# Layer 3: new per-chunk split of edge columns between the indirect-DMA gather and the TensorE one-hot gather

A Trainium2 kernel in raw Bass, reviewed for correctness before it was run.

## The reference

~~~python
import numpy as np
import jax
import jax.numpy as jnp
def _softmax(x, axis=-1):
    return jax.nn.softmax(x, axis=axis)
def _gelu(x):
    return jax.nn.gelu(x, approximate=True)
def _silu(x):
    return jax.nn.silu(x)
def _sigmoid(x):
    return jax.nn.sigmoid(x)
def _layernorm(x, axis=-1, eps=1e-05):
    m = jnp.mean(x, axis=axis, keepdims=True)
    v = jnp.var(x, axis=axis, keepdims=True)
    return (x - m) / jnp.sqrt(v + eps)
def _scatter_add(tgt, idx, src, axis=0):
    return tgt.at[idx].add(src)
def _segment_sum(src, seg, n):
    return jax.ops.segment_sum(src, seg, n)
kernel_name = 'mk_gnn_preln_d4_gnn_r8_3b8757'
def setup_inputs(seed: int=0):
    np.random.seed(seed)
    _w = jnp.asarray
    def _rec_inputs():
        import jax
        import jax.numpy as jnp
        _gk = jax.random.key(seed)
        x = -0.0005121 + 1.001 * jax.random.normal(jax.random.fold_in(_gk, 1), (12500, 32), jnp.float32)
        src = jax.random.randint(jax.random.fold_in(_gk, 2), (400000,), 0, 12500, jnp.int32)
        dst = jax.random.randint(jax.random.fold_in(_gk, 3), (400000,), 0, 12500, jnp.int32)
        _o = jnp.argsort(dst, stable=True)
        src = src[_o]
        dst = dst[_o]
        edge_attr_3 = 0.000549083 + 1.00031 * jax.random.normal(jax.random.fold_in(_gk, 12), (400000, 3), jnp.float32)
        edge_attr_32 = jax.random.uniform(jax.random.fold_in(_gk, 13), (400000, 32), jnp.float32, 0.0, 1)
        edge_attr_5 = -0.000325185 + 1.00005 * jax.random.normal(jax.random.fold_in(_gk, 14), (400000, 5), jnp.float32)
        edge_weight1 = 0.000452788 + 0.999756 * jax.random.normal(jax.random.fold_in(_gk, 16), (400000, 1), jnp.float32)
        return (x, src, dst, edge_attr_3, edge_attr_32, edge_attr_5, edge_weight1)
    x, src, dst, edge_attr_3, edge_attr_32, edge_attr_5, edge_weight1 = _rec_inputs()
    def _L0_gnn_setup():
        import jax, jax.numpy as jnp
        import numpy as np
        N_NODES = 12500
        N_EDGES = 200000
        D_FEAT = 32
        key = jax.random.key(seed)
        k1, k2, k3, k4 = jax.random.split(key, 4)
        rel = jax.random.normal(k1, (N_NODES, D_FEAT), dtype=jnp.float32)
        pattern = jax.random.uniform(k2, (N_EDGES, D_FEAT), dtype=jnp.float32)
        src = jax.random.randint(k3, (N_EDGES,), 0, N_NODES, dtype=jnp.int64)
        dst = jax.random.randint(k4, (N_EDGES,), 0, N_NODES, dtype=jnp.int64)
        return {'rel': rel, 'pattern': pattern, 'src': src, 'dst': dst}
    _L0_gnn_all = _L0_gnn_setup()
    _L0_gnn_in = {k: v for k, v in _L0_gnn_all.items() if k in ()}
    del _L0_gnn_all
    def _L1_gnn_setup():
        import jax, jax.numpy as jnp
        import numpy as np
        N = 12500
        E = 200000
        D = 32
        key = jax.random.key(seed)
        k_x, k_e, kq, kk, kv, ko = jax.random.split(key, 6)
        s = 1.0 / np.sqrt(D).astype(np.float32)
        x = jax.random.normal(k_x, (N, D), dtype=jnp.float32)
        edge_index = jax.random.randint(k_e, (2, E), 0, N, dtype=jnp.int64)
        Wq = jax.random.normal(kq, (D, D), dtype=jnp.float32) * s
        Wk = jax.random.normal(kk, (D, D), dtype=jnp.float32) * s
        Wv = jax.random.normal(kv, (D, D), dtype=jnp.float32) * s
        Wo = jax.random.normal(ko, (D, D), dtype=jnp.float32) * s
        return {'x': x, 'edge_index': edge_index, 'Wq': Wq, 'Wk': Wk, 'Wv': Wv, 'Wo': Wo}
    _L1_gnn_all = _L1_gnn_setup()
    _L1_gnn_in = {k: v for k, v in _L1_gnn_all.items() if k in ('Wq', 'Wk', 'Wv', 'Wo')}
    del _L1_gnn_all
    def _L2_gnn_setup():
        import jax, jax.numpy as jnp
        import numpy as np
        import math
        N_NODES = 12500
        N_EDGES = 200000
        IN_DIM = 32
        OUT_DIM = 32
        key = jax.random.key(seed)
        k1, k2, k3, k4 = jax.random.split(key, 4)
        X = jax.random.normal(k1, (N_NODES, IN_DIM), dtype=jnp.float32)
        src_idx = jax.random.randint(k2, (N_EDGES,), 0, N_NODES, dtype=jnp.int64)
        dst_idx = jax.random.randint(k3, (N_EDGES,), 0, N_NODES, dtype=jnp.int64)
        stdv = 1.0 / math.sqrt(OUT_DIM)
        W = jax.random.uniform(k4, (IN_DIM, OUT_DIM), dtype=jnp.float32, minval=-stdv, maxval=stdv)
        return {'X': X, 'W': W, 'src_idx': src_idx, 'dst_idx': dst_idx}
    _L2_gnn_all = _L2_gnn_setup()
    _L2_gnn_in = {k: v for k, v in _L2_gnn_all.items() if k in ('W',)}
    del _L2_gnn_all
    def _L3_gnn_setup():
        import jax, jax.numpy as jnp
        import numpy as np
        import math
        M = 8
        COMBOS = [(0, 0, 0), (0, 1, 1), (1, 0, 1), (1, 1, 0), (1, 1, 1), (2, 1, 1)]
        def _cg_coeff(j1, m1, j2, m2, j3, m3):
            if m3 != m1 + m2:
                return 0.0
            f = math.factorial
            vmin = max(0, j2 - j3 - m1, j1 + m2 - j3)
            vmax = min(j1 + j2 - j3, j1 - m1, j2 + m2)
            pref = (2 * j3 + 1) * f(j3 + j1 - j2) * f(j3 - j1 + j2) * f(j1 + j2 - j3) / f(j1 + j2 + j3 + 1)
            pref *= f(j3 + m3) * f(j3 - m3) * f(j1 - m1) * f(j1 + m1) * f(j2 - m2) * f(j2 + m2)
            s = 0.0
            for v in range(vmin, vmax + 1):
                s += (-1) ** v / (f(v) * f(j1 + j2 - j3 - v) * f(j1 - m1 - v) * f(j2 + m2 - v) * f(j3 - j2 + m1 + v) * f(j3 - j1 - m2 + v))
            return math.sqrt(pref) * s
        def _su2_cg(l1, l2, l3):
            C = np.zeros((2 * l1 + 1, 2 * l2 + 1, 2 * l3 + 1), dtype=np.complex128)
            for m1 in range(-l1, l1 + 1):
                for m2 in range(-l2, l2 + 1):
                    m3 = m1 + m2
                    if -l3 <= m3 <= l3:
                        C[m1 + l1, m2 + l2, m3 + l3] = _cg_coeff(l1, m1, l2, m2, l3, m3)
            return C
        def _qmat(l):
            q = np.zeros((2 * l + 1, 2 * l + 1), dtype=np.complex128)
            for m in range(-l, 0):
                q[l + m, l + abs(m)] = 1 / np.sqrt(2)
                q[l + m, l - abs(m)] = -1j / np.sqrt(2)
            q[l, l] = 1.0
            for m in range(1, l + 1):
                q[l + m, l + abs(m)] = (-1) ** m / np.sqrt(2)
                q[l + m, l - abs(m)] = 1j * (-1) ** m / np.sqrt(2)
            return (-1j) ** l * q
        def _so3_cg(l1, l2, l3):
            C = np.einsum('ij,kl,mn,ikn->jlm', _qmat(l1), _qmat(l2), np.conj(_qmat(l3)).T, _su2_cg(l1, l2, l3))
            assert np.abs(C.imag).max() < 1e-06
            C = C.real
            return C / np.linalg.norm(C)
        CG = {c: jnp.asarray(_so3_cg(*c), dtype=jnp.float32) for c in COMBOS}
        N, E = (12500, 200000)
        ks = jax.random.split(jax.random.key(seed), 6)
        return {'node_irreps': jax.random.normal(ks[0], (N, 4 * M), jnp.float32), 'edge_index': jax.random.randint(ks[1], (2, E), 0, N, dtype=jnp.int32), 'sh0': jax.random.normal(ks[2], (E, 1), jnp.float32), 'sh1': jax.random.normal(ks[3], (E, 3), jnp.float32), 'sh2': jax.random.normal(ks[4], (E, 5), jnp.float32), 'W': jax.random.normal(ks[5], (len(COMBOS), M, M), jnp.float32)}
    _L3_gnn_all = _L3_gnn_setup()
    _L3_gnn_in = {k: v for k, v in _L3_gnn_all.items() if k in ('W',)}
    del _L3_gnn_all
    return {'x': x, 'src': src, 'dst': dst, 'edge_attr_3': edge_attr_3, 'edge_attr_32': edge_attr_32, 'edge_attr_5': edge_attr_5, 'edge_weight1': edge_weight1, 'L1_gnn_Wq': _L1_gnn_in['Wq'], 'L1_gnn_Wk': _L1_gnn_in['Wk'], 'L1_gnn_Wv': _L1_gnn_in['Wv'], 'L1_gnn_Wo': _L1_gnn_in['Wo'], 'L2_gnn_W': _L2_gnn_in['W'], 'L3_gnn_W': _L3_gnn_in['W']}
def reference(x, src, dst, edge_attr_3, edge_attr_32, edge_attr_5, edge_weight1, L1_gnn_Wq, L1_gnn_Wk, L1_gnn_Wv, L1_gnn_Wo, L2_gnn_W, L3_gnn_W):
    import jax
    import jax.numpy as jnp
    def _L0_gnn_ref(rel, pattern, src, dst):
        import jax, jax.numpy as jnp
        import numpy as np
        N_NODES = 12500
        N_EDGES = 200000
        D_FEAT = 32
        msg = rel[src] * pattern
        sums = jax.ops.segment_sum(msg, dst, num_segments=N_NODES)
        deg = jax.ops.segment_sum(jnp.ones((msg.shape[0],), msg.dtype), dst, num_segments=N_NODES)
        h_N = sums / jnp.maximum(deg, 1.0)[:, None]
        return h_N + rel
    def _L1_gnn_ref(x, edge_index, Wq, Wk, Wv, Wo):
        import jax, jax.numpy as jnp
        import numpy as np
        N = 12500
        E = 200000
        D = 32
        sender, receiver = (edge_index[0], edge_index[1])
        n = x.shape[0]
        scale = x.shape[1] ** (-0.5)
        Q = x @ Wq
        K = x @ Wk
        V = x @ Wv
        scores = jnp.sum(Q[receiver] * K[sender], axis=1) * scale
        smax = jax.ops.segment_max(scores, receiver, num_segments=n)
        alpha = jnp.exp(scores - smax[receiver])
        Z = jax.ops.segment_sum(alpha, receiver, num_segments=n)
        alpha = alpha / (Z[receiver] + 1e-06)
        out = jax.ops.segment_sum(alpha[:, None] * V[sender], receiver, num_segments=n)
        return x + out @ Wo
    def _L2_gnn_ref(X, W, src_idx, dst_idx):
        import jax, jax.numpy as jnp
        import numpy as np
        import math
        N_NODES = 12500
        N_EDGES = 200000
        IN_DIM = 32
        OUT_DIM = 32
        agg = jax.ops.segment_sum(X[src_idx], dst_idx, num_segments=N_NODES)
        return agg @ W
    def _L3_gnn_ref(node_irreps, edge_index, sh0, sh1, sh2, W):
        import jax, jax.numpy as jnp
        import numpy as np
        import math
        M = 8
        COMBOS = [(0, 0, 0), (0, 1, 1), (1, 0, 1), (1, 1, 0), (1, 1, 1), (2, 1, 1)]
        def _cg_coeff(j1, m1, j2, m2, j3, m3):
            if m3 != m1 + m2:
                return 0.0
            f = math.factorial
            vmin = max(0, j2 - j3 - m1, j1 + m2 - j3)
            vmax = min(j1 + j2 - j3, j1 - m1, j2 + m2)
            pref = (2 * j3 + 1) * f(j3 + j1 - j2) * f(j3 - j1 + j2) * f(j1 + j2 - j3) / f(j1 + j2 + j3 + 1)
            pref *= f(j3 + m3) * f(j3 - m3) * f(j1 - m1) * f(j1 + m1) * f(j2 - m2) * f(j2 + m2)
            s = 0.0
            for v in range(vmin, vmax + 1):
                s += (-1) ** v / (f(v) * f(j1 + j2 - j3 - v) * f(j1 - m1 - v) * f(j2 + m2 - v) * f(j3 - j2 + m1 + v) * f(j3 - j1 - m2 + v))
            return math.sqrt(pref) * s
        def _su2_cg(l1, l2, l3):
            C = np.zeros((2 * l1 + 1, 2 * l2 + 1, 2 * l3 + 1), dtype=np.complex128)
            for m1 in range(-l1, l1 + 1):
                for m2 in range(-l2, l2 + 1):
                    m3 = m1 + m2
                    if -l3 <= m3 <= l3:
                        C[m1 + l1, m2 + l2, m3 + l3] = _cg_coeff(l1, m1, l2, m2, l3, m3)
            return C
        def _qmat(l):
            q = np.zeros((2 * l + 1, 2 * l + 1), dtype=np.complex128)
            for m in range(-l, 0):
                q[l + m, l + abs(m)] = 1 / np.sqrt(2)
                q[l + m, l - abs(m)] = -1j / np.sqrt(2)
            q[l, l] = 1.0
            for m in range(1, l + 1):
                q[l + m, l + abs(m)] = (-1) ** m / np.sqrt(2)
                q[l + m, l - abs(m)] = 1j * (-1) ** m / np.sqrt(2)
            return (-1j) ** l * q
        def _so3_cg(l1, l2, l3):
            C = np.einsum('ij,kl,mn,ikn->jlm', _qmat(l1), _qmat(l2), np.conj(_qmat(l3)).T, _su2_cg(l1, l2, l3))
            assert np.abs(C.imag).max() < 1e-06
            C = C.real
            return C / np.linalg.norm(C)
        CG = {c: jnp.asarray(_so3_cg(*c), dtype=jnp.float32) for c in COMBOS}
        N, E = (node_irreps.shape[0], edge_index.shape[1])
        src = node_irreps[edge_index[0]]
        feats = {0: src[:, :M][:, :, None], 1: src[:, M:].reshape(E, M, 3)}
        sh = {0: sh0, 1: sh1, 2: sh2}
        msg = {0: jnp.zeros((E, M, 1), node_irreps.dtype), 1: jnp.zeros((E, M, 3), node_irreps.dtype)}
        for idx, (le, ln, lo) in enumerate(COMBOS):
            base = jnp.einsum('ijk,ei,emj->emk', CG[le, ln, lo], sh[le], feats[ln])
            msg[lo] = msg[lo] + jnp.einsum('io,eik->eok', W[idx], base)
        tgt = edge_index[1]
        agg0 = jax.ops.segment_sum(msg[0].reshape(E, M), tgt, num_segments=N)
        agg1 = jax.ops.segment_sum(msg[1].reshape(E, 3 * M), tgt, num_segments=N)
        return jnp.concatenate([agg0, agg1], axis=1)
    edge_index = jnp.stack([src, dst])
    h = jnp.maximum(_layernorm(x, axis=-1), 0.0)
    x = x + _L0_gnn_ref(h, edge_attr_32, src, dst)
    h = jnp.maximum(_layernorm(x, axis=-1), 0.0)
    x = x + _L1_gnn_ref(h, edge_index, L1_gnn_Wq, L1_gnn_Wk, L1_gnn_Wv, L1_gnn_Wo)
    h = jnp.maximum(_layernorm(x, axis=-1), 0.0)
    x = x + _L2_gnn_ref(h, L2_gnn_W, src, dst)
    h = jnp.maximum(_layernorm(x, axis=-1), 0.0)
    x = x + _L3_gnn_ref(h, edge_index, edge_weight1, edge_attr_3, edge_attr_5, L3_gnn_W)
    return x
_drawn_inputs = setup_inputs
def setup_inputs(seed=0):
    import zlib
    import numpy as np
    out = dict(_drawn_inputs(seed))
    spreads = {}
    factors = {'edge_attr_32': 4.846, 'L1_gnn_Wk': 3.029}
    for name, (base, spread) in spreads.items():
        noise = np.random.default_rng([zlib.crc32(name.encode()), seed]).standard_normal(out[name].shape)
        drawn = base * np.exp(spread * noise) if base else spread * noise
        out[name] = jnp.asarray(drawn.astype(out[name].dtype))
    for name, factor in factors.items():
        out[name] = (out[name] * factor).astype(out[name].dtype)
    return out
~~~

## The kernel before

This version passed the check below.

Parts that the change does not touch are left out, as marked.

~~~python
from contextlib import ExitStack
import math
import numpy as np
import concourse.bass as bass
from concourse import mybir
F32 = mybir.dt.float32
I32 = mybir.dt.int32
I16 = mybir.dt.int16
BF16 = mybir.dt.bfloat16
F32R = mybir.dt.float32r
ALU = mybir.AluOpType
ACT = mybir.ActivationFunctionType
AX_X = mybir.AxisListType.X
P = 128
D = 32
G = 4
J = 25
CH = D * J
RING = 5
LAYERS = 4
PT = 14
SH = 9
BIG = 1.0e30
H0 = 14
PE_COLS = ((6, 6, 6, 6, 6), (4, 4, 4, 4, 4), (7, 6, 7, 6, 7), (3, 3, 3, 3, 3))
PE_MAX = max(max(c) for c in PE_COLS)
BIT_BUFS = (3, 2, 3, 3)
TILE_BUFS = (3, 4, 3, 3)
LN_EPS = 1.0e-5
Z_EPS = 1.0e-6
START = 1
HALF = CH // 2
M_COL, Z_COL = D, D + D // 2
LAYER3_TERMS = [(0, 0), (0, 1)] + [(c, i) for c in (1, 2, 3) for i in (2, 3, 4)] + [(c, 5) for c in range(4, 9)]
def gnn_kernel(nc, x_in, src_c, src_pe, dst_c, dst_w, pattern_c, sh_c, wq, wk, wv, wo, w2, w3,
               c_ones, c_tri, c_group, c_iota, c_half, c_sel, c_expand, c_coupling, c_target, out):
    KT = x_in.shape[1]
    NCH = src_c.shape[0]
    TURNS = NCH // RING
    PIECES = KT // PT
    N_PAD = KT * P
    GE = NCH * CH
    E = G * GE
    PC = PT * D
    H1 = KT // H0
    KEYS = PE_MAX * (NCH + 2)
    assert NCH % RING == 0 and KT % PT == 0 and all(sum(PE_COLS[l]) % b[l] == 0 for l in range(LAYERS) for b in (TILE_BUFS, BIT_BUFS))
    h_table = nc.dram_tensor("h_table", [N_PAD, D], F32, kind="Internal").ap()
    q_table = nc.dram_tensor("q_table", [N_PAD, D], F32, kind="Internal").ap()
    q_edges = nc.dram_tensor("q_edges", [E + N_PAD, D], F32, kind="Internal").ap()
    key_rows = nc.dram_tensor("key_rows", [NCH + 2, PE_MAX * P], I16, kind="Internal").ap()
    sums = nc.dram_tensor("sums", [E, D], F32, kind="Internal").ap()
    attn = nc.dram_tensor("attn", [E, 2 * D], F32, kind="Internal").ap()
    q_chunks = q_edges[0:E, :].rearrange("(c p j) f -> c p (j f)", p=P, j=J)
    sums_chunks = sums.rearrange("(c p j) f -> c p (j f)", p=P, j=J)
    attn_chunks = attn.rearrange("(c p j) f -> c p (j f)", p=P, j=J)
    with ExitStack() as ctx:
        def sb(name, shape, dt=F32):
            return ctx.enter_context(nc.sbuf_tensor(name, shape, dt))
        def sem(name):
            return ctx.enter_context(nc.semaphore(name))
        def sems(name, n=RING):
            return [sem(f"{name}{r}") for r in range(n)]
        xs = sb("xs", [P, KT, D])
        end_row = sb("end_row", [P, KT], I32)
        begin_row = sb("begin_row", [P, KT], I32)
        part_mask = sb("part_mask", [P, 4, KT])
        part_mean = sb("part_mean", [P, 4, KT])
        counts = sb("counts", [P, KT])
        border = sb("border", [P, 3, 2 * D])
        ln = sb("ln", [P, 4, PT])
        aw = sb("aw", [P, 6, PT])
        idx = sb("idx", [P, RING, J], I32)
        first_idx = sb("first_idx", [G, 1], I32)
        first_q = sb("first_q", [G, D])
        rows = sb("rows", [P, RING, CH])
        edge_in = sb("edge_in", [P, RING, CH])
        dwin = sb("dwin", [P, RING, CH + 1], I32)
        outs = sb("outs", [P, RING, 2 * CH])
        node_rows = outs[:, :, :].rearrange("p r c -> p (r c)")
        h_parts = sb("h_parts", [P, 2, KT * D], F32R)
        keys = sb("keys", [P, RING, PE_MAX * P], I16)
        h0_of = sb("h0_of", [P, KEYS], I16)
        h0_mask = sb("h0_mask", [P, PE_MAX, H0])
        tile_rows = sb("tile_rows", [P, H0 * D])
        target = sb("target", [P, H1, 2], I16)
        one_hots = [sb(f"one_hot{b}", [P, H1, P], F32R) for b in range(max(TILE_BUFS))]
        bit_hots = [sb(f"bit_hot{b}", [P, H1, P], BF16)[:, :, :] for b in range(2)]
        work = sb("work", [P, 14, CH])
        (hT, qT, keep, qh, prod, u, d, Z, ph, O, mz_m, mz, nb, s_sb) = (work[:, k, :] for k in range(14))
        one_hot_lo = work[:, 5:7, :].rearrange("p a c -> p (a c)").bitcast(BF16).rearrange("p (j n) -> p j n", n=P)
        one_hot_hi = work[:, 7:9, :].rearrange("p a c -> p (a c)").bitcast(BF16)[:, 0:J * KT]\
            .rearrange("p (j n) -> p j n", n=KT)
        node_work = work[:, 10:14, :].rearrange("p a c -> p (a c)")[:, 0:6 * PC].rearrange("p (a c) -> p a c", c=PC)
        h_new, nT, nt = node_work[:, 0:2, :], node_work[:, 2:4, :], node_work[:, 4:6, :]
        mx = sb("mx", [P, CH + 1])
        carry = sb("carry", [P, 4])
        sh_parts, shT = u[:, 0:CH // 2].bitcast(BF16), u[:, CH // 2:CH].bitcast(BF16)
        sh_rest = d[:, 0:J * SH].rearrange("p (j c) -> p j c", c=SH)
        rise = qT
        weighted = [qT, qh, prod]
        bit_hots.append(nb[:, 0:H1 * P // 2].bitcast(BF16).rearrange("p (h n) -> p h n", n=P))
        spare = work[:, 13, 6 * PC - 3 * CH:CH]
        dst_t = spare[:, 0:RING * J].bitcast(I32).rearrange("p (r j) -> p r j", j=J)
        dst_parts = spare[:, RING * J:RING * J + 2 * J].bitcast(I32).rearrange("p (a j) -> p a j", j=J)
        dst_pairs = spare[:, RING * J + 2 * J:RING * J + 4 * J].bitcast(I16).rearrange("p (a j b) -> p a j b", j=J, b=2)
        part_bias = hT[:, 0:4 * KT].rearrange("p (a k) -> p a k", k=KT)
        ones, tri = mx[:, 0:P], mx[:, P:2 * P]
        group_ones = sb("group_ones", [P, P])
        iota = sb("iota", [P, P], I16)
        half = sb("half", [P, 3])
        sel = sb("sel", [P, SH, P], BF16)
        staged = [0]
        def stage(parts, *shape):
            n = int(np.prod(shape))
            at, staged[0] = staged[0], staged[0] + n
            flat = node_rows[0:parts, at:at + n]
            return flat if len(shape) == 1 else flat.rearrange("p (a b) -> p a b", b=shape[1])
        sel_f = stage(P, SH * P)
        expand = stage(8, P)
        coupling = stage(P, len(LAYER3_TERMS), D)
        eps = sb("eps", [P, 1])
        w_in = stage(D, 4, D)
        w_t = stage(D, 3, D)
        w_t_wide = stage(D, 2, P)
        w3_in = stage(8, 6, 8)
        w3_wide = stage(8, 6, D)
        w3_full = stage(P, 6, D)
        t_sum = stage(P, SH, D)
        t_tmp = stage(P, D)
        early = work[:, 2:10, :].rearrange("p a c -> p (a c)")[:, 0:6 * KEYS].rearrange("p (a k) -> p a k", a=3)
        src_i, src_f = [early[:, k, :].bitcast(I32) for k in (0, 1)], [early[:, k, :] for k in (2, 1)]
        key_i16 = stage(P, -(-KEYS // 2)).bitcast(I16)[:, 0:KEYS]
        bd_q = sb("bd_q", [P, P])
        bd_vo = sb("bd_vo", [P, P])
        bd_w2 = sb("bd_w2", [P, P])
        bd_t = sb("bd_t", [P, SH, P])
        banks = [ctx.enter_context(nc.psum_tensor(f"bank{b}", [P, 512], F32)) for b in range(6)]
        bcast = banks[0:3]
        tile_banks = banks[3:6] + banks[0:2]
        node_ps = banks[5]
        acc = ctx.enter_context(nc.psum_tensor("acc", [P, 2, 512], F32))
        consts_loaded, weights_loaded, x_loaded = sem("consts_loaded"), sem("weights_loaded"), sem("x_loaded")
        zeros_ready, q_zeroed = sem("zeros_ready"), sem("q_zeroed")
        idx_loaded, dwin_loaded, edge_loaded = sems("idx_loaded"), sems("dwin_loaded"), sems("edge_loaded")
        dst_loaded = sems("dst_loaded")
        rows_gathered = [sems(f"rows_gathered{a}_") for a in range(2)]
        chunk_begun = sem("chunk_begun")
        parts_ready, keys_ready, keys_stored, keys_loaded = sem("parts_ready"), sem("keys_ready"), sem("keys_stored"), sems("keys_loaded")
        one_hot_made, one_hot_cast, tile_ready, tile_used, picked = sem("one_hot_made"), sem("one_hot_cast"), sem("tile_ready"), sem("tile_used"), sem("picked")
        rows_used, edge_used, keep_ready = sems("rows_used"), sems("edge_used"), sems("keep_ready")
        outs_ready, outs_stored = sems("outs_ready"), sems("outs_stored")
        one_hot_ready, counts_ready, counts_added = sem("one_hot_ready"), sem("counts_ready"), sem("counts_added")
        prod_ready, score_ready, score_copied, nb_ready = sem("prod_ready"), sem("score_ready"), sem("score_copied"), sem("nb_ready")
        decay_in, decay_ready, p_in, p_ready = sem("decay_in"), sem("decay_ready"), sem("p_in"), sem("p_ready")
        mx_ready, rise_ready, mz_m_ready = sem("mx_ready"), sem("rise_ready"), sem("mz_m_ready")
        shT_ready = sem("shT_ready")
        bcast_ready, weighted_ready, weighted_used = sems("bcast_ready", 3), sems("weighted_ready", 3), sems("weighted_used", 3)
        msg_copied = sem("msg_copied")
        mask_made = sem("mask_made")
        step = sem("step")
        h_ready, h_stored = sem("h_ready"), sems("h_stored", 2)
        q_ready, q_stored, q_scattered = sem("q_ready"), sem("q_stored"), sem("q_scattered")
        first_loaded, first_gathered, first_stored = sem("first_loaded"), sem("first_gathered"), sem("first_stored")
        node_index_ready, node_gathered = sem("node_index_ready"), sems("node_gathered", PIECES)
        border_loaded = sem("border_loaded")
        prep_lhs, prep_ps = sem("prep_lhs"), sem("prep_ps")
        var_ready, std_ready = sem("var_ready"), sem("std_ready")
        part_in, part_exp = sem("part_in"), sem("part_exp")
        mix_in, mix_ps, mix_out = sem("mix_in"), sem("mix_ps"), sem("mix_out")
        x_ready, x_stored = sem("x_ready"), sem("x_stored")
        block = ctx.enter_context(nc.Block())
        def use(l, t, more=0):
            return t + (l * TURNS + 1 + more)
        def gathers(l, t, r):
            each = 16 * (J - PE_COLS[l][r])
            return t * each + (each + (16 * TURNS * (J - PE_COLS[l - 2][r]) if l >= 2 else 0))
        per_turn = [sum(c) for c in PE_COLS]
        tile_base = [sum(TURNS * per_turn[k] + PE_COLS[k][0] for k in range(l)) for l in range(LAYERS + 1)]
        def first_tile(l, chunk):
            return chunk // RING * per_turn[l] + sum(PE_COLS[l][0:chunk % RING])
        def tiles(l, chunk, which):
            return [first_tile(l, chunk) + q for q in which if q < PE_COLS[l][chunk % RING]]
        def place(l, i):
            chunk = max(c for c in range(3 * RING) if first_tile(l, c) <= i)
            return chunk, i - first_tile(l, chunk)
        one_hot_base = [tile_base[l] + sum(TILE_BUFS[0:l]) for l in range(LAYERS + 1)]
        def tile_no(base, l, t, i):
            return base[l] + i if t is None else t * per_turn[l] + (base[l] + i)
        def keys_use(l, t, chunk):
            n = l * (TURNS + (1 if chunk % RING < 2 else 0)) + chunk // RING + 1
            return n if t is None else t + n
        def chunk_no(l, t, r, more=0):
            return t * RING + (l * NCH + r + 1 + more)
        @block.sync
        def _(sp):
            sp.dma_start(xs[:, :, :], x_in).then_inc(x_loaded, 16)
            sp.dma_start(src_i[0], src_pe).then_inc(consts_loaded, 16)
            for tile, const in ((ones, c_ones), (tri, c_tri), (group_ones, c_group), (iota, c_iota), (half, c_half),
                                (expand, c_expand)):
                sp.dma_start(tile[:, :], const).then_inc(consts_loaded, 16)
            sp.dma_start(sel_f, c_sel).then_inc(consts_loaded, 16)
            sp.dma_start(coupling[:, :, :], c_coupling).then_inc(consts_loaded, 16)
            sp.dma_start(target[:, :, :], c_target).then_inc(consts_loaded, 16)
            for n, w in enumerate((wq, wk, wv, wo)):
                sp.dma_start(w_in[:, n, :], w).then_inc(weights_loaded, 16)
            sp.dma_start(w3_in[:, :, :], w3.rearrange("n i o -> i n o")).then_inc(weights_loaded, 16)
            sp.wait_ge(zeros_ready, 1)
            for g in range(G):
                sp.dma_start(bd_w2[D * g:D * g + D, D * g:D * g + D], w2).then_inc(weights_loaded, 16)
            sp.dma_start(first_idx[:, :], dst_c[0, 0:P:D, 0:1], allow_slow_non_contiguous=True).then_inc(first_loaded, 16)
            def store_h(n):
                q = n % PIECES
                sp.wait_ge(h_ready, n + 1)
                sp.dma_start(h_table[q * PT * P:(q + 1) * PT * P, :].rearrange("(k p) f -> p k f", p=P),
                             h_new[:, n % 2, :].rearrange("p (k f) -> p k f", f=D)).then_inc(h_stored[n % 2], 16)
            for q in range(PIECES):
                store_h(q)
            sp.wait_ge(keys_ready, 1)
            sp.dma_start(key_rows.rearrange("c k -> (c k)").rearrange("(p n) -> p n", p=P), key_i16).then_inc(keys_stored, 16)
            def load_keys(l, t, chunk):
                n = PE_COLS[l][chunk % RING] * P
                c = bass.ds(chunk if t is None else t * RING + chunk, 1)
                sp.dma_start(keys[:, chunk % RING, 0:n], key_rows[c, PE_MAX * P - n:PE_MAX * P].broadcast_to([P, n]))\
                    .then_inc(keys_loaded[chunk % RING], 16)
# ... lines 226 to 277 left out
        def _(pool):
            for l in range(LAYERS):
# ... lines 280 to 297 left out
                with pool.Fori(0, TURNS) as t:
                    for r in range(RING):
                        pool.wait_ge(rows_used[r], use(l, t, START - 1))
                        pool.wait_ge(idx_loaded[r], use(l, t) * 16)
                        pool.sem_inc(chunk_begun, 1)
                        for j in range(J - PE_COLS[l][r]):
                            nc.gpsimd.indirect_dma_start(
                                out=rows[:, r, j * D:(j + 1) * D], out_offset=None, in_=h_table[:, :],
# ... lines 306 to 316 left out
        def _(act):
# ... lines 318 to 332 left out
            def cast_first(l):
                for i in range(PE_COLS[l][0] + TILE_BUFS[l]):
                    cast_one_hot(l, None, i)
            def cast_next(l, t, r, which):
# ... lines 337 to 391 left out
        def _(pe):
# ... lines 393 to 409 left out
            def gather_first(l):
                pe.wait_ge(parts_ready, PIECES * (l + 1))
                for i in range(PE_COLS[l][0]):
                    gather_tile(l, None, i)
            def gather_next(l, t, r, which):
# ... lines 415 to 482 left out
        def _(v):
# ... lines 484 to 550 left out
            def mask_h0(l, t, chunk):
                n = PE_COLS[l][chunk % RING]
                at = chunk * PE_MAX + PE_MAX - n
                of = h0_of[:, bass.ds(at if t is None else t * (RING * PE_MAX) + at, n)]
                nc.vector.tensor_tensor(h0_mask[:, 0:n, :], of.unsqueeze(2).broadcast_to([P, n, H0]),
                                        iota[:, 0:H0].unsqueeze(1).broadcast_to([P, n, H0]), ALU.is_equal).then_inc(mask_made, 1)
            def pick(l, t, i):
# ... lines 558 to 568 left out
                v.wait_ge(tile_used, tile_no(tile_base, l, t, i + 1))
                j = J - PE_COLS[l][chunk % RING] + q
                nc.vector.reduce_sum(rows[:, chunk % RING, j * D:(j + 1) * D], tile_rows[:, :].rearrange("p (h f) -> p f h", f=D),
                                     axis=AX_X).then_inc(picked, 1)
            def pick_first(l):
                for i in range(TILE_BUFS[l]):
                    make_one_hot(l, None, i)
                for i in range(PE_COLS[l][0]):
                    pick(l, None, i)
            def pick_next(l, t, r, which):
# ... lines 579 to 655 left out
            A = [work[:, k, 0:KT] for k in (2, 3, 4, 5, 6, 7, 8, 9)]
# ... lines 657 to 848 left out
            pick_first(3)
            pick_after = [[(2 * SH * (k + 1)) // (n + 1) for k in range(n)] for n in PE_COLS[3]]
            steps3 = steps[0]
            per_chunk3 = 5
# ... lines 853 to 881 left out
def coupling_coefficients():
# ... lines 883 to 893 left out
    def complex_cg(l1, l2, l3):
        C = np.zeros((2 * l1 + 1, 2 * l2 + 1, 2 * l3 + 1), np.complex128)
# ... lines 896 to 911 left out
    for l1, l2, l3 in ((0, 0, 0), (0, 1, 1), (1, 0, 1), (1, 1, 0), (1, 1, 1), (2, 1, 1)):
        C = np.einsum("ij,kl,mn,ikn->jlm", to_real(l1), to_real(l2), np.conj(to_real(l3)).T, complex_cg(l1, l2, l3)).real
# ... lines 914 to 949 left out
_INS = ("x_in", "src_c", "src_pe", "dst_c", "dst_w", "pattern_c", "sh_c", "wq", "wk", "wv", "wo", "w2", "w3",
        "c_ones", "c_tri", "c_group", "c_iota", "c_half", "c_sel", "c_expand", "c_coupling", "c_target")
def laid_out(a):
    n, e = a["x"].shape[0], a["src"].shape[0]
    KT = -(-n // (P * PT)) * PT
    NCH = e // (G * CH)
# ... lines 956 to 975 left out
def kernel(**inputs):
# ... lines 977 to 981 left out
    args = [nc.dram_tensor(name, a.shape, mybir.dt.from_np(a.dtype), kind="ExternalInput").ap() for name, a in arrays.items()]
    args.append(nc.dram_tensor("out", arrays["x_in"].shape, F32, kind="ExternalOutput").ap())
# ... lines 984 to 988 left out
~~~

## The change

Each chunk of 25 edge columns is gathered in two ways: most columns by indirect DMA from `h_table`, and a few by TensorE one-hot products. In layer 3 the change lowers the TensorE share from three columns in every chunk to a mix of three and two. This moves three columns per turn back to the DMA path and relieves the TensorE and VectorE work in that layer. The turn's total of 12 stays divisible by the buffer counts, so buffer indices still repeat from turn to turn.

~~~diff
--- before.py
+++ after.py
@@ -21,9 +21,9 @@
 PT = 14
 SH = 9
 BIG = 1.0e30
 H0 = 14
-PE_COLS = ((6, 6, 6, 6, 6), (4, 4, 4, 4, 4), (7, 6, 7, 6, 7), (3, 3, 3, 3, 3))
+PE_COLS = ((6, 6, 6, 6, 6), (4, 4, 4, 4, 4), (7, 6, 7, 6, 7), (3, 2, 2, 3, 2))
 PE_MAX = max(max(c) for c in PE_COLS)
 BIT_BUFS = (3, 2, 3, 3)
 TILE_BUFS = (3, 4, 3, 3)
 LN_EPS = 1.0e-5
~~~

## The check

The check is the build for the chip, then a run in the instruction-level simulator with its race detector on. The run must end, and the outputs must be finite and agree with the reference within bounds. The ways it can end:

A. it passes
B. a data race: two accesses to the same memory (SBUF, PSUM or DRAM) that nothing orders, a PSUM bank conflict among them
C. a semaphore race: a wait that different increments can meet, or an increment or clear that is not ordered with a wait and can change what the wait sees
D. deadlock or hang: instructions wait on each other for ever, whether the build finds the cycle, the simulator stops, or the run times out
E. NaN or inf turns up in an output or on the way
F. wrong values: finite, but they differ from the reference by more than the check allows
G. a read of memory that was never written or still holds another tile's data, or an access out of bounds
H. the build refuses the kernel: no space, an operand or instruction that the hardware rules do not allow, or a check of the builder such as low-precision accumulation
I. the chip stops the program with an error

## The review, before the run

The edit changes one constant, but every engine's counts in layer 3 derive from it.

**Sizes.** E = 400000 and G·CH = 3200, so NCH = 125 and TURNS = 25. `per_turn[3]` drops from 15 to 12. The assertion holds, since 12 % 3 = 0 for both `TILE_BUFS[3]` and `BIT_BUFS[3]`. `PE_MAX` stays 7, so `keys`, `h0_of` and `key_rows` keep their shapes.

**Safe on inspection.**
- Pool issues `J - PE_COLS[l][r]` gathers, and `gathers` uses the same term per slot. Its carry for l = 3 comes from layer 1, which is unchanged.
- `tile_base[3]` and `one_hot_base[3]` sum only layers 0 to 2, so the bases do not move.
- `load_keys`, `mask_h0` and the destination column `J - PE_COLS[l][chunk % RING] + q` all take the last n columns of the chunk's row. Each column is therefore covered once.
- Uneven splits already work in layer 2 with (7, 6, 7, 6, 7). `tiles` clips with `q < PE_COLS[l][chunk % RING]`, and `pick_after` is built per entry. Its subscript is hidden, so whether it uses r or r + 1 is a smaller doubt.
- Numerics, dtypes and PSUM banks are untouched.

**Least trusted: the one-hot lookahead against the keys that are loaded.** `pick_first` makes `TILE_BUFS[l]` one-hots before the first pick. `cast_first` casts `PE_COLS[l][0] + TILE_BUFS[l]` of them in the prologue, and `one_hot_base` adds `TILE_BUFS` per layer. So picking tile i also makes the one-hot of tile i + `TILE_BUFS[l]`.

Keys exist for two chunks past the current one. `key_rows` has `NCH + 2` rows, and `keys_use` gives one extra load per layer only where `chunk % RING < 2`. This suffices only if the lookahead from a chunk's last tile stays in the next chunk, that is, if `TILE_BUFS[l]` is at most the next chunk's tile count. Old values: layer 0 has 3 against 6, layer 1 has 4 against 4, layer 2 has 3 against 6, and layer 3 had 3 against 3. Now layer 3 has 3 against 2. The assertion tests divisibility only.

**Prologue of layer 3.** `first_tile` gives 0, 3, 5, 7, 10, 12, 15, 17 for chunks 0 to 7. Picking tile 2 makes tile 5, which `place` puts in chunk 2. Chunk 2's keys come from SP's loop if, as the extra loads suggest, the prologue loads only two chunks. Progress then depends on SP's loop not needing VectorE first.

**Loop body, r = 4.** The next chunk is 5, with tiles 12, 13 and 14. Their lookahead tiles are 15, 16 and 17. Tile 17 is chunk 7, q = 0, in key slot 2.

`keys_use(3, t, 7)` is 3·25 + 7//5 + 1 + t = 77 + t. At t = 24 this is 101 loads, or 1616 on `keys_loaded[2]`. Slot 2 is loaded 25 times per layer, 100 in all, or 1600.

Slot 1 shows the formula is otherwise exact. `keys_use(3, 24, 6)` = 3·26 + 2 + 24 = 104, which equals 4·26 loads. So slot 2 is one load short at the last turn. Chunk 127 has no row in `key_rows`, whose last index is 126, so nothing can supply it.

The tail lies inside a `Fori` body, so the last turn cannot skip the lookahead. VectorE would wait on `keys_loaded[2]` for ever. ScalarE's cast of that one-hot and the rest of the kernel's work would wait behind it. If SP stores a chunk's output before it loads later keys, the stall comes sooner, with the same outcome.

**Remaining doubt.** `make_one_hot` is hidden. If it did not wait on `keys_loaded` by `place`, the deeper read of `keys` would lack its order with the DMA and would be a race instead. The per-tile `t` and `chunk` arguments of `keys_use` point to such a wait. Passing would need a clamp, which nothing visible suggests.

Chances: A 6%, B 5%, C 2%, D 80%, E 1%, F 3%, G 2%, H 1%, I 0%.

Forecast: D

## The result

The version deadlocked.

~~~text
DeadlockException: Deadlock detected!
simulate(): machine quiescent with 12 timeline(s) still parked — deadlock:
  core 0 I-1105: parked on SemWait { wait: SyncWait { sync_type: semaphore, id: 173, ant_name: Some("outs_stored4"), wait_mode: sem_ge_imm, wait_value: Some(1601), wait_reg: None }, receive_overhead_ns: 0 }
  core 0 I-11767: parked on SemWait { wait: SyncWait { sync_type: semaphore, id: 141, ant_name: Some("keys_loaded2"), wait_mode: sem_ge_reg, wait_value: None, wait_reg: Some("DVE_tmp_11763") }, receive_overhead_ns: 11 }
  core 0 I-3664: parked on SemWait { wait: SyncWait { sync_type: semaphore, id: 173, ant_name: Some("outs_stored4"), wait_mode: sem_ge_imm, wait_value: Some(1601), wait_reg: None }, receive_overhead_ns: 8 }
  core 0 I-4807: parked on SemWait { wait: SyncWait { sync_type: semaphore, id: 144, ant_name: Some("one_hot_made"), wait_mode: sem_ge_reg, wait_value: None, wait_reg: Some("Activation_tmp_4804") }, receive_overhead_ns: 8 }
  core 0 I-4809: parked on DeviceAcquire { device: Engine { engine: Activation, component: WAIT_STAGE }, role: OTHER, parts: DeviceParts { mask: 65535, mode: 0 } }
  core 0 I-7612: parked on DeviceAcquire { device: Engine { engine: PE, component: WAIT_STAGE }, role: OTHER, parts: DeviceParts { mask: 65535, mode: 0 } }
  core 0 I-7612: parked on SemWait { wait: SyncWait { sync_type: semaphore, id: 194, ant_name: Some("weighted_ready2"), wait_mode: sem_ge_reg, wait_value: None, wait_reg: Some("PE_tmp_7601") }, receive_overhead_ns: 29 }
  core 0 I-7614: parked on DeviceAcquire { device: Engine { engine: PE, component: WAIT_STAGE }, role: OTHER, parts: DeviceParts { mask: 65535, mode: 0 } }
  core 0 I-7616: parked on DeviceAcquire { device: Engine { engine: PE, component: WAIT_STAGE }, role: OTHER, parts: DeviceParts { mask: 65535, mode: 0 } }
  The program has branches, so an instruction said to be still to come may never run.
  Core 0: DVE is stuck at I-11767 (RegisterAlu, just before kernel.py:548): keys_loaded2 (Sem141) is 1600 and must be >= 1616. Everything found on this core that adds to it has run; SP I-917 (DMACopy, kernel.py:224) is the last in program order.
  Core 0: PL is stuck at I-3664 (RegisterMove, just before kernel.py:313): outs_stored4 (Sem173) is 1585 and must be >= 1601. ACT I-4819 (DMACopy, kernel.py:328) adds 16 on each pass of its loop, and ACT is stuck in that loop at I-4807.
  Core 0: SP is stuck at I-1105 (DMACopy, kernel.py:265): outs_stored4 (Sem173) is 1585 and must be >= 1601. ACT I-4819 (DMACopy, kernel.py:328) adds 16 on each pass of its loop, and ACT is stuck in that loop at I-4807.
[cut]
~~~

## The repair

A later version passed the same check. Against the failing version:

~~~diff
--- before.py
+++ after.py
@@ -16,22 +16,22 @@
 G = 4
 J = 25
 CH = D * J
 RING = 5
 LAYERS = 4
 PT = 14
 SH = 9
 BIG = 1.0e30
 H0 = 14
-PE_COLS = ((6, 6, 6, 6, 6), (4, 4, 4, 4, 4), (7, 6, 7, 6, 7), (3, 2, 2, 3, 2))
+PE_COLS = ((6, 6, 6, 6, 6), (4, 4, 4, 4, 4), (7, 6, 7, 6, 7), (3, 2, 3, 2, 2))
 PE_MAX = max(max(c) for c in PE_COLS)
-BIT_BUFS = (3, 2, 3, 3)
-TILE_BUFS = (3, 4, 3, 3)
+BIT_BUFS = (3, 2, 3, 2)
+TILE_BUFS = (3, 4, 3, 2)
 LN_EPS = 1.0e-5
 Z_EPS = 1.0e-6
 START = 1
 HALF = CH // 2
 M_COL, Z_COL = D, D + D // 2
 LAYER3_TERMS = [(0, 0), (0, 1)] + [(c, i) for c in (1, 2, 3) for i in (2, 3, 4)] + [(c, 5) for c in range(4, 9)]
 def gnn_kernel(nc, x_in, src_c, src_pe, dst_c, dst_w, pattern_c, sh_c, wq, wk, wv, wo, w2, w3,
                c_ones, c_tri, c_group, c_iota, c_half, c_sel, c_expand, c_coupling, c_target, out):
     KT = x_in.shape[1]
~~~

## Why

**Fault.** The changed line is `PE_COLS = (..., (3, 2, 2, 3, 2))`. It clashes with the unchanged `TILE_BUFS = (3, 4, 3, 3)` and with the supply of keys, which stops two chunks past the end: `key_rows` has `NCH + 2` rows. With NCH = 125, its last row is 126.

**How many one-hots layer 3 makes.** By the terms in `tile_base` and `one_hot_base`, a layer picks `TURNS * per_turn[l] + PE_COLS[l][0]` tiles and makes `TILE_BUFS[l]` one-hots more. Chunk 127 starts at 25 turns' tiles plus the counts of slots 0 and 1.

- Version before: 25·15 + 3 + 3 = 381 one-hots, the last being number 380. Chunk 127 starts at 375 + 6 = 381, so nothing is asked of it.
- Failing version: 25·12 + 3 + 3 = 306, the last being 305. Chunk 127 starts at 300 + 5 = 305, so one one-hot belongs to it.

The end condition is therefore `TILE_BUFS[l] <= PE_COLS[l][1]`. The old layer 3 met it exactly, 3 against 3. Now it is 3 against 2.

**From the count to the message.** Chunk 127 uses key slot 2. `keys_use(3, t, 7)` is 3·25 + 1 + 1 + t = 77 + t. At t = 24 this is 101 loads, or 1616. Slot 2 gets no extra load per layer, because `chunk % RING < 2` is false, so it receives 4·25 = 100 loads, or 1600. The tool prints both numbers: `keys_loaded2 (Sem141) is 1600 and must be >= 1616`.

**Who waits for whom.** In SP's program order, I-917 is the last instruction that adds to `keys_loaded2`, and it has run. SP is stuck later, at I-1105. The DVE wait at I-11767 thus has no holder: the increment does not exist anywhere.

The other stalls follow. ACT is stuck at I-4807 on `one_hot_made`, in the loop that also holds its store I-4819. `outs_stored4` is 1585 = 1 + 16·99, so the hundredth store into slot 4, that of layer 3's last turn, is missing. SP and Pool both wait for 1601. PE is parked on `weighted_ready2`. That VectorE raises `one_hot_made` and `weighted_ready2` is taken from their names and the engines' roles, since those lines are left out.

**Repair.** `TILE_BUFS[3]` going from 3 to 2 removes the fault. Layer 3 then makes 300 + 3 + 2 = 305 one-hots, the last being 304, which is the second tile of chunk 126. Row 127 is no longer requested, so this is a cure and not a silenced check. The price is a shorter lookahead in that layer.

Reordering `PE_COLS[3]` to `(3, 2, 3, 2, 2)` does not cure it. Slots 0 and 1 still sum to 5, so with three tile buffers one-hot 305 would still fall in chunk 127. By the same count, the failing order with `TILE_BUFS[3] = 2` would end at 304. Neither was run alone.

`BIT_BUFS[3]` going from 3 to 2 does not enter the count. Whether it must follow `TILE_BUFS` depends on lines left out, and the evidence does not settle that, nor why the columns were reordered.

## On a chip

Yes: the wait asks for an increment that no instruction makes, so VectorE would stop there on a chip as well and the run would end in an execution timeout. This rests on the counts in the code and on the Trainium skill's page "Debugging Trainium Hangs", which names unsatisfiable semaphore waits as a cause of hangs; nothing was run on a chip.

## The review in hindsight

The review forecast D and predicted the failing semaphore and both values. The deciding step was working `keys_use(3, t, 7)` out at the last trip, "At t = 24 this is 101 loads, or 1616", and setting it against the loads that exist, "100 in all, or 1600". Checking slot 1 the same way, where 104 equals 4·26, showed that the formula had no slack.

One statement is stricter than the run bears out. The review says the keys suffice only "if `TILE_BUFS[l]` is at most the next chunk's tile count", as though it held at every slot. In the failing version the lookahead also skips a chunk before slots 1, 2 and 4 within each turn, yet VectorE reached the last turn. Only the end of the layer lacks keys, and there only slot 1's count matters: `TILE_BUFS[l] <= PE_COLS[l][1]`.

The hedge "If SP stores a chunk's output before it loads later keys" did not apply. The message shows ACT issuing the store that feeds `outs_stored4`, and SP past its last load into key slot 2.

## What to carry to other kernels

When a change lowers the work per step in a pipeline with a fixed lookahead, recount how many steps ahead that lookahead now reaches, above all on the last trip. Compare the highest wait value on each ring slot with the sum of the increments that slot receives over the whole program. An assertion that checks only divisibility says nothing about reach, and a configuration that fitted with equality has no slack to give.
